# A change to a kernel

A Trainium2 kernel in raw Bass. Each change is traced through the code before it is run; then its result is given, and at the end why.

## The inputs

The reference program's inputs, by name, type and shape:

~~~text
x: float32 [16, 256, 256]
ctx_512: float32 [16, 256, 128]
L0_attn_Wq: float32 [256, 256]
L0_attn_Wk: float32 [256, 256]
L0_attn_Wv: float32 [256, 256]
L0_attn_lambda_params: float32 [4]
L0_attn_g1: float32 [256]
L0_attn_g2: float32 [16]
L0_attn_g3: float32 [256]
L0_attn_W1: float32 [256, 256]
L0_attn_W2: float32 [256, 256]
L0_xattn_Wq: float32 [256, 256]
L0_xattn_bq: float32 [256]
L0_xattn_Wk: float32 [128, 256]
L0_xattn_bk: float32 [256]
L0_xattn_Wv: float32 [128, 256]
L0_xattn_bv: float32 [256]
L0_ffn_wi: float32 [1024, 256]
L0_ffn_bi: float32 [1024]
L0_ffn_wo: float32 [256, 1024]
L0_ffn_bo: float32 [256]
L0_ffn_lora_A: float32 [8, 16, 256]
L0_ffn_lora_B: float32 [8, 1024, 16]
L0_ffn_gate_w: float32 [8, 256]
L0_ffn_gate_b: float32 [8]
~~~

## The kernel

This version passes the check below. Parts that the changes do not touch are left out, as marked.

~~~python
from contextlib import ExitStack
import numpy as np
import concourse.bass as bass
from concourse import mybir
F32 = mybir.dt.float32
F32R = mybir.dt.float32r
BF16 = mybir.dt.bfloat16
ALU = mybir.AluOpType
ACT = mybir.ActivationFunctionType
AX_X = mybir.AxisListType.X
P = 128
UNITS = 16
T = 256
TT = T // P
D = 256
KD = D // P
H, HD = 16, 16
GT = P // H
GROUPS = T // GT
# ... lines 20 to 27 left out
SLOT_FULL = 16 * (UNITS // 2)
class Unit:
    def __init__(self, pair, offset, least):
        self.pair, self.offset = pair, offset
        self.index = 2 * pair + offset
        self.slot = offset % 2
        self.turn = pair + offset // 2
        self.least = least
    def has(self, back):
        return self.least >= back
    def before(self, back):
        return Unit(self.pair, self.offset - back, self.least - back)
def nth(u, per_unit, k, loops=0):
    return u.index * per_unit + (k + loops * UNITS * per_unit)
def landed(u, dmas=1, loops=0):
    return u.turn * (16 * dmas) + 16 * dmas + loops * SLOT_FULL * dmas
def over_units(eng, units, stages):
    last = max(lag for lag, _ in stages)
    deepest = 4 if last <= 2 else 6
    assert last + 2 <= deepest and units % 2 == 0
    def step(t, pair=None):
        for lag, emit in stages:
            if pair is not None:
                emit(Unit(pair, t - lag, deepest - lag))
            elif 0 <= t - lag < units:
                emit(Unit(0, t - lag, t - lag))
    for t in range(deepest):
        step(t)
    with eng.Fori(deepest // 2, units // 2) as pair:
        for t in range(2):
            step(t, pair)
    for t in range(units, units + last):
        step(t)
def decoder(nc, x, ctx_512, Wq, Wk, Wv, lam, g1, g2, g3, W1, W2,
            xWq, xbq, xWk, xbk, xWv, xbv, wi, bi, wo, bo, lora_A, lora_B, gate_w, gate_b, out):
    assert x.shape == (UNITS, T, D)
    with ExitStack() as ctx:
        names = set()
        def sb(name, shape, dt=F32, where=ctx):
            return where.enter_context(nc.sbuf_tensor(name, shape, dt))
        def sem(name):
            assert name not in names
            names.add(name)
            return ctx.enter_context(nc.semaphore(name))
        bank = [ctx.enter_context(nc.psum_tensor(f"bank{i}", [P, 512], F32)) for i in range(8)]
# ... lines 73 to 83 left out
        gwT = pair("gwT", [P, KD, P])
        identf = sb("identf", [P, P])
        identb = sb("identb", [P, P], BF16)
        g1c = sb("g1c", [P, KD])
# ... lines 88 to 94 stand in the diff
        bqbk = sb("bqbk", [P, 1])
        bqk = sb("bqk", [P, 1])
        qfac = sb("qfac", [P, 1])
        slotmask = sb("slotmask", [P, GT])
        tril = sb("tril", [P, EX, EX])
        mhalf = sb("mhalf", [P, GROUPS])
        qkv_d = nc.dram_tensor("qkv_scratch", (3, UNITS, T, D), F32).ap()
        w_d = nc.dram_tensor("attn_scratch", (UNITS, T, D), F32).ap()
        x1_d = nc.dram_tensor("x1_scratch", (UNITS, T, D), F32).ap()
        x2_d = nc.dram_tensor("x2_scratch", (UNITS, T, D), F32).ap()
# ... lines 105 to 107 left out
        with ExitStack() as a:
            n_in = sb("n_in", [P, 2, D], F32, a)
            nat = {"q": n_in}
            for key in ("k", "v", "w1", "w2", "xq"):
                nat[key] = sb("n_" + key, [P, 2, D], F32, a)
# ... lines 113 to 124 left out
            g2raw = sb("g2raw", [P, H, HD], F32, a)
# ... lines 126 to 131 left out
        s_w = {k: sem("w_" + k) for k in ("early", "late", "small")}
# ... lines 133 to 151 left out
        with ExitStack() as a:
            xin = sb("xin", [P, 2, TT, D], F32, a)
            a_st = sb("a_st", [P, 2, TT, 6], F32, a)
            a_mv = sb("a_mv", [P, 2, TT, 2], F32, a)
            a_ve = sb("a_ve", [P, 2, TT], F32, a)
            a_rs = sb("a_rs", [P, 2, TT], F32, a)
            a_xn = sb("a_xn", [P, 2, TT, D], F32, a)
            a_xT = [pair(f"a_xT{i}", [P, KD, T], a) for i in range(2)]
            a_neg = sb("a_neg", [P, 2, 512], F32, a)
            a_exp = sb("a_exp", [P, 2, 512], F32, a)
            a_elu = sb("a_elu", [P, 2, 512], F32, a)
            a_out = sb("a_out", [P, 2, TT, 3 * D], F32, a)
        a_qk, a_v, a_negd, a_expd = sem("a_qk"), sem("a_v"), sem("a_negd"), sem("a_expd")
        a_elud, a_fin, a_vcopy = sem("a_elud"), sem("a_fin"), sem("a_vcopy")
        with ExitStack() as a:
            h_k = sb("h_k", [P, 2, 512], F32, a)
            h_v = sb("h_v", [P, 2, 512], F32, a)
            h_q = sb("h_q", [P, 2, 512], F32, a)
# ... lines 170 to 185 stand in the diff
            m_x = sb("m_x", [P, 2, TT, D], F32, a)
            m_sq = sb("m_sq", [P, TT, D], F32, a)
            m_ss = sb("m_ss", [P, TT * H], F32, a)
            m_ms = sb("m_ms", [P, TT * H], F32, a)
            m_rh = sb("m_rh", [P, TT * H], F32, a)
# ... lines 191 to 236 left out
        c_cnhi, c_cnlo = sem("c_cnhi"), sem("c_cnlo")
        c_u, c_uhi, c_ulo = sem("c_u"), sem("c_uhi"), sem("c_ulo")
        c_s, c_mxd, c_mrd, c_nbd, c_pd, c_invd = sem("c_s"), sem("c_mxd"), sem("c_mrd"), sem("c_nbd"), sem("c_pd"), sem("c_invd")
        c_pturned, c_phi, c_plo = sem("c_pturned"), sem("c_phi"), sem("c_plo")
# ... lines 241 to 246 stand in the diff
            f_ve = sb("f_ve", [P, 2, TT], F32, a)
            f_rs = sb("f_rs", [P, 2, TT], F32, a)
            f_xn = sb("f_xn", [P, 2, TT, D], F32, a)
            f_xT = [pair(f"f_xT{i}", [P, KD, T], a) for i in range(2)]
# ... lines 251 to 272 left out
            f_h2 = sb("f_h2", [P, 2, 512], F32, a)
            f_hs = sb("f_hs", [P, 2, 512], F32, a)
            f_hT = [pair(f"f_hT{i}", [P, FT, T], a) for i in range(2)]
            f_y = sb("f_y", [P, 2, TT, D], F32, a)
# ... lines 277 to 283 stand in the diff
        def blocks(key, rows, k):
            return [nat[key][:, m, k * P:(k + 1) * P] for m in rows]
        jobs = []
        for k in range(KD):
# ... lines 288 to 290 left out
        for key, dst in (("w1", w1T), ("w2", w2T)):
            jobs.append((blocks(key, (0, 1), 0) + blocks(key, (0, 1), 1), dst, None, None))
# ... lines 293 to 296 left out
        for j in range(0, FT, 2):
            jobs.append((blocks("wo", (0, 1), j) + blocks("wo", (0, 1), j + 1), woT, ("rows", j), None))
# ... lines 299 to 303 left out
        def target(part, at):
            if at is None:
                return part[:, :, :].rearrange("p a b -> p (a b)")
            if at[0] == "rows":
                return part[:, at[1]:at[1] + 2, :].rearrange("p a b -> p (a b)")
# ... lines 309 to 315 stand in the diff
            eng.sem_inc(s_passed, 1)
        def flat(ap):
            return ap.rearrange("p a b -> p (a b)")
        block = ctx.enter_context(nc.Block())
        @block.sync
        def _(sp):
            loads = [(nat["q"][:, m, :], Wq.rearrange("(h e) f -> e h f", e=HD)[8 * m:8 * m + 8]) for m in range(2)]
            loads += [(nat[k], w.rearrange("(m p) f -> p m f", p=P)) for k, w in
                      (("k", Wk), ("v", Wv), ("w1", W1), ("w2", W2), ("xq", xWq), ("xk", xWk), ("xv", xWv))]
            for dst, src in loads:
                sp.dma_start(dst if len(dst.shape) < 3 else dst[:, :, :], src).then_inc(s_w["early"], 16)
            small = [(g1c[:, :], g1.rearrange("(k p) -> p k", p=P)),
# ... lines 328 to 334 stand in the diff
                     (bqc[:, :], xbq.rearrange("(k p) -> p k", p=P)),
                     (bkc[:, :], xbk.rearrange("(k p) -> p k", p=P))]
            for dst, src in small:
                sp.dma_start(dst, src, allow_slow_non_contiguous=True).then_inc(s_w["small"], 16)
# ... lines 339 to 344 left out
            for dst, src in late:
                sp.dma_start(dst, src).then_inc(s_w["late"], 16)
            assert (len(loads), len(small), len(late)) == (N_EARLY, N_SMALL, N_LATE)
            sp.wait_ge(s_foldlo, 3)
            sp.wait_ge(s_wlo, len(jobs))
            def load_x(u):
                if u.has(2):
                    sp.wait_ge(ln_norm, nth(u, 1, -1, 0))
                apart(sp)
                sp.dma_start(xin[:, u.slot], x_t[u.index]).then_inc(ln_in[u.slot], 16)
            def store_qkv(u):
                sp.wait_ge(a_fin, nth(u, 2 * 3, 6))
                sp.wait_ge(a_vcopy, nth(u, 1, 1))
                for s in range(3):
                    sp.dma_start(tiles(qkv_d[s])[u.index],
                                 a_out[:, u.slot, :, s * D:(s + 1) * D]).then_inc(a_stored[u.slot], 16)
            over_units(sp, UNITS, [(0, load_x), (2, store_qkv)])
            for i in range(2):
                sp.wait_ge(a_stored[i], 3 * SLOT_FULL)
            def regroup(u, s):
                return qkv_d[s, u.index].rearrange("(g t) (h e) -> t h g e", t=GT, e=HD)
            def load_kv(u):
                if u.has(2):
                    sp.wait_ge(h_part["k"][3], nth(u, 1, -1))
                    sp.wait_ge(h_part["v"][3], nth(u, 1, -1))
                apart(sp)
                for dst, s, landing in ((h_k, 1, h_kin), (h_v, 2, h_vin)):
                    sp.dma_start(dst[:, u.slot].rearrange("p (g e) -> p g e", e=HD), regroup(u, s)).then_inc(landing[u.slot], 16)
            def load_q(u):
                if u.has(2):
                    sp.wait_ge(h_part["q"][3], nth(u, 1, -1))
                apart(sp)
                sp.dma_start(h_q[:, u.slot].rearrange("p (g e) -> p g e", e=HD), regroup(u, 0)).then_inc(h_qin[u.slot], 16)
            def store_w(u):
                sp.wait_ge(h_wd, nth(u, 1, 1))
# ... lines 380 to 386 stand in the diff
                if u.has(2):
                    sp.wait_ge(m_n1d, nth(u, 1, -1))
                    sp.wait_ge(m_xad, nth(u, 1, -1))
                apart(sp)
                sp.dma_start(m_w[:, u.slot], tiles(w_d)[u.index]).then_inc(m_in[u.slot], 16)
                sp.dma_start(m_x[:, u.slot], x_t[u.index]).then_inc(m_in[u.slot], 16)
            def store_x1(u):
                sp.wait_ge(m_yd, nth(u, 1, 1))
                apart(sp)
                sp.dma_start(x1_t[u.index], m_y[:, u.slot]).then_inc(stored[u.slot], 16)
            over_units(sp, UNITS, [(0, load_w), (2, store_x1)])
            for i in range(2):
                sp.wait_ge(stored[i], 2 * SLOT_FULL)
            def load_xc(u):
                if u.has(2):
                    sp.wait_ge(c_xbd, nth(u, 1, -1))
                    apart(sp)
                    sp.wait_ge(ln_norm, nth(u, 1, -1, 1))
                    apart(sp)
                    sp.wait_ge(c_cnlo, nth(u, 1, -1))
                    apart(sp)
                    sp.wait_ge(c_cturned, nth(u, 1, -1))
                apart(sp)
                sp.dma_start(c_x[:, u.slot], x1_t[u.index]).then_inc(ln_in[u.slot], 16)
                sp.dma_start(c_c[:, u.slot], ctx_t[u.index]).then_inc(c_cin[u.slot], 16)
            def store_x2(u):
                sp.wait_ge(c_yd, nth(u, 2, 2))
                apart(sp)
                sp.dma_start(x2_t[u.index], c_y[:, u.slot]).then_inc(stored[u.slot], 16)
# ... lines 416 to 421 stand in the diff
                    apart(sp)
                    sp.wait_ge(f_xbd, nth(u, 1, -1))
                apart(sp)
                sp.dma_start(f_x[:, u.slot], x2_t[u.index]).then_inc(ln_in[u.slot], 16)
            def store_out(u):
                sp.wait_ge(f_yd, nth(u, 2, 2))
                apart(sp)
                sp.dma_start(out_t[u.index], f_y[:, u.slot]).then_inc(stored[u.slot], 16)
            over_units(sp, UNITS, [(0, load_x2), (4, store_out)])
            for i in range(2):
                sp.wait_ge(stored[i], 4 * SLOT_FULL)
        def product(pe, acc, left, right, first=True, last=True, skip=False):
            for n, (a, b) in enumerate(((1, 0), (0, 1), (0, 0))):
# ... lines 435 to 438 left out
        def _(pe):
            pe.wait_ge(s_const, 1)
            pe.wait_ge(s_w["early"], 16 * N_EARLY)
            for n, (blks, _, _, _) in enumerate(jobs):
                if n == EARLY:
                    pe.wait_ge(s_w["late"], 16 * N_LATE)
                if n >= 4:
                    pe.wait_ge(s_stage, n - 3)
                for i, b in enumerate(blks):
# ... lines 448 to 471 left out
            def turn(dst, tile):
                for k in range(KD):
                    for i in range(TT):
                        ins = pe.transpose(dst[:, k * T + i * P:k * T + (i + 1) * P],
# ... lines 476 to 501 left out
            over_units(pe, UNITS, [(2, project), (1, turn_x)])
            pe.wait_ge(a_elud, 2 * UNITS)
            pe.wait_ge(a_vcopy, UNITS)
            PAIRS = [(2, 0), (0, 2), (1, 1), (1, 0), (0, 1), (0, 0)]
            def grouped(acc, wide, parts):
# ... lines 507 to 529 stand in the diff
                if u.has(2):
                    pe.wait_ge(m_lo, nth(u, 1, -1))
                turn(bank[u.slot], m_a2[:, u.slot]).then_inc(m_turned, 1)
            def hidden(u):
# ... lines 534 to 552 left out
            over_units(pe, UNITS, [(2, hidden), (1, turn_attn), (2, mixed)])
            pe.wait_ge(m_yd, UNITS)
            def turn_cx(u):
                pe.wait_ge(c_cin[u.slot], landed(u))
# ... lines 557 to 605 left out
            over_units(pe, UNITS, [(2, scores), (1, turn_cx), (2, turn_p), (2, value), (1, queries), (2, crossed)])
            pe.wait_ge(c_yd, 2 * UNITS)
# ... lines 608 to 612 left out
            def adapters_in(u):
# ... lines 614 to 617 left out
                for n, w in enumerate((gwT, laT)):
# ... lines 619 to 682 left out
            over_units(pe, UNITS, [(2, adapters_in), (3, hidden_a), (2, turn_logits), (4, fed(0)),
                                   (3, hidden_b), (2, turn_masks), (1, turn_f), (4, fed(1))])
        @block.scalar
        def _(act):
            act.wait_ge(s_w["small"], 16 * N_SMALL)
            for n, (blks, _, _, k) in enumerate(jobs):
# ... lines 689 to 692 left out
                act.activation(stage[:, n % 2, 0:width], bank[n % 4][:, 0:width], ACT.Copy,
                               scale=g1c[:, k:k + 1] if k is not None else 1.0).then_inc(s_stage, 1)
            act.wait_ge(s_fold, 1)
            act.activation(flat(xqT[:, :, :]), bank[4][:, :], ACT.Copy).then_inc(s_foldc, 1)
            act.activation(flat(xkT[:, :, :]), bank[5][:, 0:2 * C], ACT.Copy).then_inc(s_foldc, 1)
            act.wait_ge(s_lam, 1)
            act.activation(lexp[:, :], lprod[:, :], ACT.Exp).then_inc(s_lamexp, 1)
            act.wait_ge(s_foldm, 1)
            act.activation(flat(mT[0][:, :, :]), bank[6][:, 0:2 * C], ACT.Copy).then_inc(s_folde, 1)
            act.activation(wbkrow[:, :], bank[7][:, 0:D], ACT.Copy).then_inc(s_folde, 1)
            act.activation(bqbk[:, :], bank[7][:, D:D + 1], ACT.Copy).then_inc(s_folde, 1)
            act.activation(bqk[:, :], bank[7][:, D + 8:D + 9], ACT.Copy).then_inc(s_folde, 1)
            act.activation(xwv[0][:, :], nat["xv"][:, 0, :], ACT.Copy).then_inc(s_folde, 1)
            act.wait_ge(s_foldlo, 3)
            act.wait_ge(s_wlo, len(jobs))
            def a_split(u):
                act.wait_ge(ln_turned, nth(u, 1, 1, 0))
                if u.has(2):
                    act.wait_ge(a_v, nth(u, 1, -1))
                act.activation(flat(a_xT[u.slot][0][:, :, :]), bank[4 * u.slot][:, :], ACT.Copy).then_inc(ln_hi, 1)
            def a_exps(u):
                for i in range(TT):
                    b = bank[4 * u.slot + 1 + i]
                    act.wait_ge(a_qk, nth(u, 2, i + 1))
                    act.activation(a_neg[:, i], b[:, :], ACT.Relu, scale=-1.0).then_inc(a_negd, 1)
                    act.wait_ge(a_negd, nth(u, 2, i + 1))
                    if u.has(1):
                        act.wait_ge(a_elud, nth(u, 2, i - 1))
                    act.activation(a_exp[:, i], a_neg[:, i], ACT.Exp, scale=-1.0).then_inc(a_expd, 1)
                act.wait_ge(a_v, nth(u, 1, 1))
                if u.has(2):
                    act.wait_ge(a_stored[u.slot], u.turn * 48)
                act.activation(a_out[:, u.slot, :, 2 * D:3 * D],
                               bank[4 * u.slot + 3][:, :].rearrange("p (i d) -> p i d", i=TT),
                               ACT.Copy).then_inc(a_vcopy, 1)
            over_units(act, UNITS, [(2, a_exps), (1, a_split)])
            for i in range(2):
                act.wait_ge(a_stored[i], 3 * SLOT_FULL)
            def part1(key, dst, src):
                act.activation(dst[:, 0], src, ACT.Copy).then_inc(h_part[key][0], 1)
            def part2(u, key, dst, r):
                act.wait_ge(h_part[key][1], nth(u, 1, 1))
                act.activation(dst[:, 1], h_r[:, r], ACT.Copy).then_inc(h_part[key][2], 1)
# ... lines 736 to 742 stand in the diff
                    act.wait_ge(h_kv, nth(u, 1, -1))
                part1("v", h_vp[:, u.slot], h_v[:, u.slot])
                part2(u, "k", h_kp, 0)
                part2(u, "v", h_vp[:, u.slot], 1)
# ... lines 747 to 767 stand in the diff
                act.wait_ge(m_in[u.slot], landed(u, 2))
                if u.has(1):
                    act.wait_ge(m_ssd, nth(u, 1, 0))
                act.activation(flat(m_sq[:, :, :]), flat(m_w[:, u.slot]), ACT.Square).then_inc(m_sqd, 1)
# ... lines 772 to 778 left out
            def m_split(u):
# ... lines 780 to 782 left out
                act.activation(flat(m_aT[u.slot][0][:, :, :]), bank[u.slot][:, :], ACT.Copy).then_inc(m_hi, 1)
# ... lines 784 to 788 left out
            over_units(act, UNITS, [(1, m_squares), (2, m_gelus), (1, m_squares3), (1, m_split)])
            for i in range(2):
                act.wait_ge(stored[i], 2 * SLOT_FULL)
            def c_context(u):
# ... lines 793 to 795 left out
                act.activation(c_cT[u.slot][0][:, :], bank[1][:, 0:T], ACT.Copy).then_inc(c_chi, 1)
            def c_split(u):
# ... lines 798 to 800 left out
                act.activation(flat(c_xT[u.slot][0][:, :, :]), bank[0][:, :], ACT.Copy).then_inc(ln_hi, 1)
            def c_exps(u):
# ... lines 803 to 806 left out
                for i in range(TT):
                    act.activation(c_p[:, i], bank[3][:, i * T:(i + 1) * T], ACT.Exp, bias=c_nb[:, i:i + 1],
                                   accum_out=c_sum[:, i:i + 1]).then_inc(c_pd, 1)
            def c_psplit(u):
# ... lines 811 to 813 left out
                act.activation(flat(c_pT[0][:, :, :]), bank[4][:, :], ACT.Copy).then_inc(c_phi, 1)
            def c_osplit(u):
# ... lines 816 to 818 left out
                act.activation(c_oT[0][:, :], bank[5][:, 0:T], ACT.Copy).then_inc(c_ohi, 1)
            over_units(act, UNITS, [(1, c_context), (2, c_exps), (1, c_split), (2, c_psplit), (2, c_osplit)])
            for i in range(2):
                act.wait_ge(stored[i], 3 * SLOT_FULL)
            def f_split(u):
# ... lines 824 to 826 left out
                act.activation(flat(f_xT[u.slot][0][:, :, :]), bank[0][:, :], ACT.Copy).then_inc(ln_hi, 1)
            def f_adapters(u):
# ... lines 829 to 831 left out
                act.activation(f_lT[:, :], bank[1][:, 0:T], ACT.Copy).then_inc(f_lTd, 1)
                if u.has(2):
                    act.wait_ge(f_adm, nth(u, 3, -3))
                act.activation(f_a[:, u.slot], bank[1][:, T:2 * T], ACT.Copy).then_inc(f_ad_, 1)
            def f_exps(u):
# ... lines 837 to 839 left out
                act.activation(flat(f_ex[:, :, :]), flat(f_sh[:, :, :]), ACT.Exp).then_inc(f_exd, 1)
            def relus(u, j, ready, out_slot, done, back):
                act.wait_ge(ready, nth(u, 4, j + 1))
                if j >= 2 or u.has(1):
                    act.wait_ge(f_hsd, nth(u, 4, j - 1))
                for c in range(2):
                    f = 2 * j + c
                    ins = act.activation(out_slot[:, j % 2, c * T:(c + 1) * T], bank[4 + j][:, c * T:(c + 1) * T],
                                         ACT.Relu, bias=bic[:, f:f + 1])
                ins.then_inc(done, 1)
# ... lines 850 to 859 left out
            over_units(act, UNITS, [(2, f_adapters), (3, relus_a), (2, f_exps), (3, relus_b), (1, f_split)])
        @block.vector
        def _(dve):
# ... lines 863 to 865 left out
            dve.wait_ge(s_w["small"], 16 * N_SMALL)
            dve.tensor_tensor(lprod[:, :], lamt[:, 0:4:2], lamt[:, 1:4:2], ALU.mult).then_inc(s_lam, 1)
            dve.wait_ge(s_small, 1)
            for k in range(2):
                ins = dve.tensor_scalar(bkwide[:, k, :], onesw[:, :], bkc[:, k:k + 1], None, ALU.mult)
            ins.then_inc(s_small, 1)
            for h in range(H):
                dve.tensor_scalar(g2row[:, h, :], g2raw[:, 0, :], 1.0 - LAMBDA_INIT, None, ALU.mult)
            for n, (blks, dst, at, k) in enumerate(jobs):
                width = len(blks) * P
                dve.wait_ge(s_stage, n + 1)
                dve.tensor_copy(target(dst[0], at), stage[:, n % 2, 0:width]).then_inc(s_whi, 1)
                if n % 2:
                    dve.wait_ge(s_whi, n + 1)
                    dve.wait_ge(s_wlo, n)
                    dve.tensor_tensor(target(dst[1], at), stage[:, n % 2, 0:width],
                                      target(dst[0], at).bitcast(F32), ALU.subtract).then_inc(s_wlo, 1)
            dve.wait_ge(s_lamexp, 1)
            dve.tensor_tensor(ldiff[:, :], lexp[:, 1:2], lexp[:, 0:1], ALU.subtract).then_inc(s_lam, 1)
            dve.wait_ge(s_lam, 2)
            dve.tensor_scalar(qfac[:, :], ldiff[:, :], LAMBDA_INIT, HEAD_SCALE, ALU.subtract, ALU.mult).then_inc(s_foldlo, 1)
            dve.wait_ge(s_folde, 5)
            dve.tensor_tensor(flat(mT[1][:, :, :]), bank[6][:, 0:2 * C], flat(mT[0][:, :, :]).bitcast(F32),
                              ALU.subtract).then_inc(s_foldlo, 1)
            dve.tensor_tensor(xwv[1][:, :], nat["xv"][:, 0, :], xwv[0][:, :].bitcast(F32), ALU.subtract).then_inc(s_foldlo, 1)
            dve.wait_ge(s_foldlo, 3)
            dve.wait_ge(s_wlo, len(jobs))
            def moments(u, loops, src, st, mv):
                dve.wait_ge(ln_in[u.slot], landed(u, 1, loops))
                for i in range(TT):
                    ins = dve.bn_stats(st[:, u.slot, i, :], src[:, u.slot, i, :])
                ins.then_inc(ln_stats, 1)
                dve.wait_ge(ln_stats, nth(u, 1, 1, loops))
                apart(dve)
# ... lines 900 to 902 left out
            def normalise(u, loops, src, mv, rs, dst):
                dve.wait_ge(ln_rstd, nth(u, 1, 1, loops))
                for i in range(TT):
                    ins = dve.tensor_scalar(dst[:, u.slot, i, :], src[:, u.slot, i, :], mv[:, u.slot, i, 0:1],
                                            rs[:, u.slot, i:i + 1], ALU.subtract, ALU.mult)
                ins.then_inc(ln_norm, 1)
            def low(u, hi_done, hi, lo, src, done, loops=0):
                dve.wait_ge(hi_done, nth(u, 1, 1, loops))
                dve.tensor_tensor(lo, src, hi.bitcast(F32), ALU.subtract).then_inc(done, 1)
# ... lines 912 to 920 left out
            def a_elus(u):
                for i in range(TT):
                    dve.wait_ge(a_expd, nth(u, 2, i + 1))
                    if u.has(1):
                        dve.wait_ge(a_fin, nth(u, 6, 3 * i - 3))
                    dve.scalar_tensor_tensor(out=a_elu[:, i], in0=bank[4 * u.slot + 1 + i][:, :], scalar=0.0,
                                             in1=a_exp[:, i], op0=ALU.max, op1=ALU.add).then_inc(a_elud, 1)
            over_units(dve, UNITS, [(1, a_moments), (2, a_elus), (1, a_normalise), (1, a_low)])
            for i in range(2):
                dve.wait_ge(a_stored[i], 3 * SLOT_FULL)
            def rest(u, key, src, dst, r):
                dve.wait_ge(h_part[key][0], nth(u, 1, 1))
                if u.has(1):
                    dve.wait_ge(h_part[key][3], nth(u, 1, 0))
                dve.tensor_tensor(h_r[:, r], src, dst[:, 0], ALU.subtract).then_inc(h_part[key][1], 1)
# ... lines 936 to 967 stand in the diff
                dve.wait_ge(m_sqd, nth(u, 1, 1))
                if u.has(1):
                    dve.wait_ge(m_msd, nth(u, 1, 0))
                dve.tensor_reduce(m_ss[:, :], m_sq[:, :, :].rearrange("p i (h e) -> p (i h) e", e=HD),
                                  AX_X, ALU.add).then_inc(m_ssd, 1)
            def m_heads(u):
                dve.wait_ge(m_rhd, nth(u, 1, 1))
                wide = m_rh[:, :].rearrange("p (n o) -> p n o", o=1).broadcast_to([P, TT * H, HD])
                dve.tensor_tensor(m_n1[:, :, :].rearrange("p i (h e) -> p (i h) e", e=HD),
                                  m_w[:, u.slot].rearrange("p i (h e) -> p (i h) e", e=HD), wide, ALU.mult).then_inc(m_n1d, 1)
# ... lines 978 to 980 left out
                for i in range(TT):
                    ins = dve.tensor_tensor(m_at[:, i], m_n1[:, i], g2row[:, :, :].rearrange("p h e -> p (h e)"), ALU.mult)
                ins.then_inc(m_atd, 1)
            def m_third(u):
                dve.wait_ge(m_r3d, nth(u, 1, 1))
                dve.wait_ge(m_s3d, nth(u, 2, 2))
                for i in range(TT):
                    ins = dve.scalar_tensor_tensor(out=m_t3[:, i], in0=m_at[:, i], scalar=m_r3[:, i:i + 1],
                                                   in1=g3row[:, :], op0=ALU.mult, op1=ALU.mult)
# ... lines 990 to 992 left out
            def m_gsplit(u):
# ... lines 994 to 999 left out
                dve.tensor_tensor(lo, m_g[:, u.slot], hi.bitcast(F32), ALU.subtract).then_inc(m_glo, 1)
# ... lines 1001 to 1006 left out
            over_units(dve, UNITS, [(1, m_sums), (2, m_gsplit), (1, m_heads), (1, m_third), (1, m_low), (2, m_residual)])
# ... lines 1008 to 1023 left out
            def c_usplit(u):
# ... lines 1025 to 1029 left out
                dve.scalar_tensor_tensor(out=c_uT[u.slot][1][:, :], in0=bank[2][:, 0:T], scalar=bqk[:, 0:1],
                                         in1=c_uT[u.slot][0][:, :].bitcast(F32), op0=ALU.add,
                                         op1=ALU.subtract).then_inc(c_ulo, 1)
            def c_max(u):
# ... lines 1034 to 1042 left out
                dve.scalar_tensor_tensor(out=c_nb[:, :], in0=c_r[:, u.slot], scalar=bqbk[:, 0:1], in1=c_mr[:, :],
                                         op0=ALU.add, op1=ALU.subtract).then_inc(c_nbd, 1)
# ... lines 1045 to 1050 left out
            def c_residual(u):
# ... lines 1052 to 1056 left out
                for i in range(TT):
                    dve.scalar_tensor_tensor(out=c_y[:, u.slot, i], in0=bank[6 + u.slot][:, i * D:(i + 1) * D],
                                             scalar=c_inv[:, i:i + 1], in1=c_xb[:, u.slot, i],
                                             op0=ALU.mult, op1=ALU.add).then_inc(c_yd, 1)
            over_units(dve, UNITS, [(1, c_moments), (2, c_max), (1, c_clow), (1, c_normalise), (2, c_plow),
# ... lines 1062 to 1076 left out
                ins.then_inc(chain["sem"], 1)
                dve.wait_ge(chain["sem"], nth(u, LINKS, chain["n"]))
            def f_shift(u):
                chain["n"] = 0
                dve.wait_ge(f_lturned, nth(u, 1, 1))
                link(u, dve.tensor_tensor(f_lg[:, :, :], bank[1][:, 0:TT * P].rearrange("p (i e) -> p i e", i=TT)[:, :, 0:EX],
                                          gbrow[:, :].rearrange("p (o e) -> p o e", o=1).broadcast_to([P, TT, EX]), ALU.add))
                link(u, dve.tensor_reduce(f_mx[:, :], f_lg[:, :, :], AX_X, ALU.max))
                dve.tensor_tensor(f_sh[:, :, :], f_lg[:, :, :],
                                  f_mx[:, :].rearrange("p (i o) -> p i o", o=1).broadcast_to([P, TT, EX]),
                                  ALU.subtract).then_inc(f_top1, 1)
            def f_rank(u):
# ... lines 1089 to 1091 left out
                ins = dve.tensor_tensor(f_sc[:, :, :], f_ex[:, :, :],
                                        f_iv[:, :].rearrange("p (i o) -> p i o", o=1).broadcast_to([P, TT, EX]), ALU.mult)
                link(u, ins)
                for i in range(TT):
                    mine = f_sc[:, i, :].rearrange("p (e o) -> p e o", o=1).broadcast_to([P, EX, EX])
                    other = f_sc[:, i, :].rearrange("p (o j) -> p o j", o=1).broadcast_to([P, EX, EX])
# ... lines 1098 to 1100 left out
                for i in range(TT):
                    ins = dve.tensor_tensor(f_eq[:, i], f_eq[:, i], tril[:, :, :], ALU.mult)
# ... lines 1103 to 1110 left out
                for m in range(2):
                    for i in range(TT):
                        ins = dve.tensor_scalar(f_m[:, m, i],
                                                f_rk[:, i, :].rearrange("p (e o) -> p e o", o=1).broadcast_to([P, EX, R]),
                                                float(m), None, ALU.is_equal)
                    ins.then_inc(f_md, 1)
                link(u, dve.scalar_tensor_tensor(out=flat(f_top[:, :, :]), in0=flat(f_rk[:, :, :]), scalar=1.5,
                                                 in1=flat(f_sc[:, :, :]), op0=ALU.is_lt, op1=ALU.mult))
# ... lines 1119 to 1121 left out
                if u.has(1):
                    dve.wait_ge(f_bod, nth(u, 1, 0))
                link(u, dve.tensor_scalar(f_vs2[:, :], f_vs[:, u.slot], 2.0, None, ALU.mult))
                assert chain["n"] == LINKS
                dve.memset(f_iv[:, 0:1], 0.0).then_inc(f_top2, 1)
            def f_masked(u):
# ... lines 1128 to 1131 left out
                for m in range(2):
                    dve.tensor_tensor(f_ad[:, m], f_a[:, u.slot], bank[2][:, m * T:(m + 1) * T], ALU.mult).then_inc(f_adm, 1)
                dve.wait_ge(f_adm, nth(u, 3, 2))
                dve.tensor_tensor(f_ad[:, 1], f_ad[:, 1], f_ad[:, 0], ALU.subtract).then_inc(f_adm, 1)
# ... lines 1136 to 1141 left out
                dve.tensor_tensor(lo, flat(f_ad[:, :, :]), hi.bitcast(F32), ALU.subtract).then_inc(f_adlo, 1)
            def hidden_split(j):
                def emit(u):
# ... lines 1145 to 1150 left out
                    dve.tensor_tensor(lo, f_hs[:, j % 2], hi.bitcast(F32), ALU.subtract).then_inc(f_hlo, 1)
# ... lines 1152 to 1156 left out
            def f_residual(i):
                def emit(u):
                    dve.wait_ge(f_vkd, nth(u, 1, 1))
                    dve.wait_ge(f_o, nth(u, 2, i + 1))
                    if i == 0:
                        dve.wait_ge(f_xbd, nth(u, 1, 1))
                        if u.has(2):
                            dve.wait_ge(stored[u.slot], u.turn * 16 + 3 * SLOT_FULL)
                    dve.scalar_tensor_tensor(out=f_y[:, u.slot, i], in0=bank[3][:, i * D:(i + 1) * D],
                                             scalar=f_vk[:, u.slot, i:i + 1], in1=f_xb[:, u.slot, i],
                                             op0=ALU.mult, op1=ALU.add).then_inc(f_yd, 1)
                return emit
            over_units(dve, UNITS, [(1, f_moments), (3, f_keep), (2, f_shift), (3, hidden_split(0)), (1, f_normalise),
# ... lines 1170 to 1173 left out
        def _(pool):
            pool.memset(identf[:, :], 0.0).then_inc(s_cleared, 1)
            pool.memset(tril[:, :, :], 1.0).then_inc(s_cleared, 1)
            pool.memset(slotmask[:, :], 1.0).then_inc(s_cleared, 1)
# ... lines 1178 to 1182 left out
            pool.affine_select(out=slotmask[:, :], in_=slotmask[:, :], compare_op=ALU.is_ge, fill=0.0, base=0,
                               pattern=[[-H, GT]], channel_multiplier=1).then_inc(s_cleared, 1)
            pool.wait_ge(s_cleared, 4)
            pool.affine_select(out=slotmask[:, :], in_=slotmask[:, :], compare_op=ALU.is_gt, fill=0.0, base=H,
                               pattern=[[H, GT]], channel_multiplier=-1)
            pool.wait_ge(s_const, 1)
            pool.tensor_copy(identb[:, :], identf[:, :])
            for n, (blks, dst, at, k) in enumerate(jobs):
                if n % 2 == 0:
# ... lines 1192 to 1195 left out
                    pool.tensor_tensor(target(dst[1], at), stage[:, n % 2, 0:width],
                                       target(dst[0], at).bitcast(F32), ALU.subtract).then_inc(s_wlo, 1)
            pool.wait_ge(s_foldlo, 3)
            pool.wait_ge(s_wlo, len(jobs))
            def rstd(u, step_sem, ready, src, scale, add, tmp, out_ap, width, done, loops=0):
                pool.wait_ge(*ready)
                apart(pool)
                pool.tensor_scalar(tmp, src, scale, add, ALU.mult, ALU.add).then_inc(step_sem, 1)
                pool.wait_ge(step_sem, nth(u, 1, 1, loops))
                pool.tensor_tensor(out_ap, tmp, mhalf[:, 0:width], ALU.pow).then_inc(done, 1)
            def a_rstds(u):
# ... lines 1207 to 1210 left out
            def a_final(u):
                for i in range(TT):
                    pool.wait_ge(a_elud, nth(u, 2, i + 1))
                    if i == 0 and u.has(2):
                        pool.wait_ge(a_stored[u.slot], u.turn * 48)
                    apart(pool)
# ... lines 1217 to 1229 stand in the diff
                rest(u, "v", h_v[:, u.slot], h_vp[:, u.slot], 1)
# ... lines 1231 to 1238 stand in the diff
                if u.has(1):
                    pool.wait_ge(m_n1d, nth(u, 1, 0))
                rstd(u, m_msd, (m_ssd, nth(u, 1, 1)), m_ss[:, :], 1.0 / HD, RMS_EPS, m_ms[:, :], m_rh[:, :], TT * H, m_rhd)
            def m_rthird(u):
# ... lines 1243 to 1254 left out
            over_units(pool, UNITS, [(1, m_rheads), (1, m_rthird), (1, m_sum)])
# ... lines 1256 to 1262 left out
            def c_natural(u):
                pool.wait_ge(c_cin[u.slot], landed(u))
# ... lines 1265 to 1267 left out
                apart(pool)
                pool.tensor_scalar(hi, flat(c_c[:, u.slot]), 1.0, 0.0, ALU.mult, ALU.add).then_inc(c_cnhi, 1)
                pool.wait_ge(c_cnhi, nth(u, 1, 1))
                pool.tensor_tensor(lo, flat(c_c[:, u.slot]), hi.bitcast(F32), ALU.subtract).then_inc(c_cnlo, 1)
            def c_products(u):
# ... lines 1273 to 1275 left out
                for i in range(TT):
                    ins = pool.tensor_tensor(c_rr[:, i], c_xn[:, u.slot, i], wbkrow[:, :], ALU.mult)
# ... lines 1278 to 1280 left out
                pool.wait_ge(ln_in[u.slot], landed(u, 1, 1))
# ... lines 1282 to 1284 left out
            over_units(pool, UNITS, [(1, c_rstds), (1, c_natural), (1, c_products)])
# ... lines 1286 to 1300 left out
            def f_bias(u):
                pool.wait_ge(f_top2, nth(u, 1, 1))
                apart(pool)
                for i in range(TT):
                    ins = pool.tensor_scalar(f_bo[:, i], borow[:, :], f_vs2[:, i:i + 1], 0.0, ALU.mult, ALU.add)
                ins.then_inc(f_bod, 1)
                pool.wait_ge(f_bod, nth(u, 1, 1))
                pool.wait_ge(ln_in[u.slot], landed(u, 1, 2))
# ... lines 1309 to 1314 stand in the diff
        "L0_attn_g2", "L0_attn_g3", "L0_attn_W1", "L0_attn_W2", "L0_xattn_Wq", "L0_xattn_bq", "L0_xattn_Wk",
        "L0_xattn_bk", "L0_xattn_Wv", "L0_xattn_bv", "L0_ffn_wi", "L0_ffn_bi", "L0_ffn_wo", "L0_ffn_bo",
        "L0_ffn_lora_A", "L0_ffn_lora_B", "L0_ffn_gate_w", "L0_ffn_gate_b"]
def kernel(**inputs):
# ... lines 1319 to 1332 left out
~~~

## The check

Each version is built for the chip and then run in the instruction-level simulator with its race detector on. The run must end, and the outputs must be finite and agree with the reference within bounds. A version can fail by a data race, a semaphore race, a deadlock, NaN or inf, wrong values, a read of memory that it has not written, or a refusal by the build. The simulator fills memory that was never written with NaN and refuses most reads of bytes that still belong to an earlier tile. The race detector takes semaphore waits and drains, with what follows from them, as order. Queue order serves between TensorE's matmuls and transposes, except in the row-tile case below; on another engine it does not order a compute instruction's write after an earlier compute instruction's read, whatever the distance. It also counts as data races, when nothing orders them, two engines on one PSUM bank and 32-partition quadrant, reads included; two matmuls from different row tiles of one tiling mode into one bank and quadrant; and two Pool instructions in which different Q7 cores both read or both write the same 16 partitions, the cores being counted from each operand's start partition. A wait on an engine's compute instruction covers its earlier compute instructions. Most reads of SBUF or PSUM bytes last written under another tensor's name are refused, padding included.

## Change 1, to the kernel above

~~~diff
--- before.py
+++ after.py
@@ -88,7 +88,6 @@
         g2row = sb("g2row", [P, H, HD])
         g3row = sb("g3row", [P, D])
         bvrow = sb("bvrow", [P, D])
-        borow = sb("borow", [P, D])
         gbrow = sb("gbrow", [P, EX])
         bic = sb("bic", [P, FT])
         wbkrow = sb("wbkrow", [P, D])
@@ -170,16 +169,18 @@
             h_kp = sb("h_kp", [P, 3, 512], BF16, a)
             h_qp = sb("h_qp", [P, 3, 512], BF16, a)
             h_vp = sb("h_vp", [P, 2, 3, 512], BF16, a)
-            h_mp = sb("h_mp", [P, 3, 512], BF16, a)
-            h_r = sb("h_r", [P, 4, 512], F32, a)
-            h_kd = sb("h_kd", [P, 2, 3, GROUPS, GT, HD], BF16, a)
-            h_qd = sb("h_qd", [P, 2, 3, GROUPS, GT, HD], BF16, a)
+            h_mp = sb("h_mp", [P, 2, 3, 512], BF16, a)
+            h_r = sb("h_r", [P, 3, 512], F32, a)
             h_w = sb("h_w", [P, 512], F32, a)
+            h_wide = sb("h_wide", [P, 2, 2, 3, GT, 512], BF16, a)
+            h_kd, h_qd = h_wide[:, 0], h_wide[:, 1]
         h_kin = [sem(f"h_kin{i}") for i in range(2)]
         h_vin = [sem(f"h_vin{i}") for i in range(2)]
         h_qin = [sem(f"h_qin{i}") for i in range(2)]
         h_part = {k: [sem(f"h_{k}_{s}") for s in ("p1", "rest", "p2", "p3")] for k in "kvqm"}
-        h_kdd, h_qdd = sem("h_kdd"), sem("h_qdd")
+        h_zeroed = sem("h_zeroed")
+        h_kdd = [sem(f"h_kdd{i}") for i in range(2)]
+        h_qdd = [sem(f"h_qdd{i}") for i in range(2)]
         h_kv, h_out, h_wd = sem("h_kv"), sem("h_out"), sem("h_wd")
         with ExitStack() as a:
             m_w = sb("m_w", [P, 2, TT, D], F32, a)
@@ -241,6 +242,7 @@
         c_o, c_ohi, c_olo = sem("c_o"), sem("c_ohi"), sem("c_olo")
         c_f, c_yd = sem("c_f"), sem("c_yd")
         with ExitStack() as a:
+            borow = sb("borow", [P, D], F32, a)
             f_x = sb("f_x", [P, 2, TT, D], F32, a)
             f_st = sb("f_st", [P, 2, TT, 6], F32, a)
             f_mv = sb("f_mv", [P, 2, TT, 2], F32, a)
@@ -277,7 +279,7 @@
         f_la, f_lTd, f_ad_, f_lturned = sem("f_la"), sem("f_lTd"), sem("f_acopied"), sem("f_lturned")
         f_top1, f_exd, f_top2, f_vsd, f_md = sem("f_top1"), sem("f_exd"), sem("f_top2"), sem("f_vsd"), sem("f_md")
         f_mT, f_adm, f_adhi, f_adlo = sem("f_mT"), sem("f_adm"), sem("f_adhi"), sem("f_adlo")
-        f_bod, f_vs2d, f_xbd = sem("f_bod"), sem("f_vs2d"), sem("f_xbd")
+        f_bod, f_xbd = sem("f_bod"), sem("f_xbd")
         f_base, f_more = sem("f_base"), sem("f_more")
         f_h1d, f_h2d, f_hsd, f_hhi, f_hlo = sem("f_h1d"), sem("f_h2d"), sem("f_hsd"), sem("f_hhi"), sem("f_hlo")
         f_vkd, f_o, f_yd = sem("f_vkd"), sem("f_o"), sem("f_yd")
@@ -309,7 +311,7 @@
             if at[0] == "flat":
                 return part[:, at[1]:at[1] + 512]
             return part[:, at[0], at[1]:at[2]]
-        N_EARLY, N_SMALL, N_LATE = 9, 10, 12
+        N_EARLY, N_SMALL, N_LATE = 9, 9, 12
         f_chain = sem("f_chain")
         s_passed = sem("waits_passed")
         def apart(eng):
@@ -328,7 +330,6 @@
                      (lamt[:, :], lam.rearrange("(a n) -> a n", a=1).broadcast_to([P, 4])),
                      (g3row[:, :], g3.rearrange("(a n) -> a n", a=1).broadcast_to([P, D])),
                      (bvrow[:, :], xbv.rearrange("(a n) -> a n", a=1).broadcast_to([P, D])),
-                     (borow[:, :], bo.rearrange("(a n) -> a n", a=1).broadcast_to([P, D])),
                      (gbrow[:, :], gate_b.rearrange("(a n) -> a n", a=1).broadcast_to([P, EX])),
                      (g2raw[:, 0, :], g2.rearrange("(a n) -> a n", a=1).broadcast_to([P, HD])),
                      (bic[:, :], bi.rearrange("(k p) -> p k", p=P)),
@@ -380,7 +381,24 @@
                 apart(sp)
                 sp.dma_start(w_d[u.index].rearrange("(g t) (h e) -> t h g e", t=GT, e=HD),
                              h_w[:, :].rearrange("p (g e) -> p g e", e=HD)).then_inc(stored[u.slot], 16)
-            over_units(sp, UNITS, [(0, load_kv), (1, load_q), (3, store_w)])
+            def spread(u, wide, parts, landing):
+                for t in range(GT):
+                    rows = slice(t * H, (t + 1) * H)
+                    sp.dma_start(wide[rows, u.slot, :, t, :], parts[rows]).then_inc(landing[u.slot], 16)
+            def spread_k(u):
+                sp.wait_ge(h_part["k"][3], nth(u, 1, 1))
+                if u.has(2):
+                    sp.wait_ge(h_kv, nth(u, 1, -1))
+                apart(sp)
+                spread(u, h_kd, h_kp, h_kdd)
+            def spread_q(u):
+                sp.wait_ge(h_part["q"][3], nth(u, 1, 1))
+                if u.has(2):
+                    sp.wait_ge(h_out, nth(u, 1, -1))
+                apart(sp)
+                spread(u, h_qd, h_qp, h_qdd)
+            sp.wait_ge(h_zeroed, UNITS)
+            over_units(sp, UNITS, [(0, load_kv), (0, load_q), (2, spread_q), (1, spread_k), (4, store_w)])
             for i in range(2):
                 sp.wait_ge(stored[i], 1 * SLOT_FULL)
             def load_w(u):
@@ -416,6 +434,7 @@
             over_units(sp, UNITS, [(0, load_xc), (2, store_x2)])
             for i in range(2):
                 sp.wait_ge(stored[i], 3 * SLOT_FULL)
+            sp.dma_start(borow[:, :], bo.rearrange("(a n) -> a n", a=1).broadcast_to([P, D])).then_inc(s_w["small"], 16)
             def load_x2(u):
                 if u.has(2):
                     sp.wait_ge(ln_norm, nth(u, 1, -1, 2))
@@ -507,23 +526,23 @@
                 for g in range(GROUPS):
                     for n, (a, b) in enumerate(PAIRS):
                         ins = pe.matmul(acc[:, g * HD:(g + 1) * HD],
-                                        wide[:, a, g].rearrange("p t e -> p (t e)"),
+                                        wide[:, a, :, g * HD:(g + 1) * HD],
                                         parts[:, b, g * HD:(g + 1) * HD],
                                         start=n == 0, stop=n == len(PAIRS) - 1)
                 return ins
             def heads_kv(u):
-                pe.wait_ge(h_kdd, nth(u, 3, 3))
+                pe.wait_ge(h_kdd[u.slot], landed(u, GT))
                 pe.wait_ge(h_part["v"][3], nth(u, 1, 1))
                 if u.has(2):
                     pe.wait_ge(h_part["m"][1], nth(u, 1, -1))
                 grouped(bank[u.slot], h_kd[:, u.slot], h_vp[:, u.slot]).then_inc(h_kv, 1)
             def heads_out(u):
-                pe.wait_ge(h_qdd, nth(u, 3, 3))
+                pe.wait_ge(h_qdd[u.slot], landed(u, GT))
                 pe.wait_ge(h_part["m"][3], nth(u, 1, 1))
                 if u.has(2):
                     pe.wait_ge(h_wd, nth(u, 1, -1))
-                grouped(bank[2 + u.slot], h_qd[:, u.slot], h_mp).then_inc(h_out, 1)
-            over_units(pe, UNITS, [(3, heads_out), (2, heads_kv)])
+                grouped(bank[2 + u.slot], h_qd[:, u.slot], h_mp[:, u.slot]).then_inc(h_out, 1)
+            over_units(pe, UNITS, [(2, heads_kv), (3, heads_out)])
             pe.wait_ge(h_wd, UNITS)
             def turn_attn(u):
                 pe.wait_ge(m_a2d, nth(u, 1, 1))
@@ -736,7 +755,7 @@
             def kv_parts(u):
                 act.wait_ge(h_kin[u.slot], landed(u))
                 if u.has(1):
-                    act.wait_ge(h_kdd, nth(u, 3, 0))
+                    act.wait_ge(h_kdd[u.before(1).slot], landed(u.before(1), GT))
                 part1("k", h_kp, h_k[:, u.slot])
                 act.wait_ge(h_vin[u.slot], landed(u))
                 if u.has(2):
@@ -747,21 +766,21 @@
             def q_parts(u):
                 act.wait_ge(h_qin[u.slot], landed(u))
                 if u.has(1):
-                    act.wait_ge(h_qdd, nth(u, 3, 0))
+                    act.wait_ge(h_qdd[u.before(1).slot], landed(u.before(1), GT))
                 part1("q", h_qp, h_q[:, u.slot])
-                part2(u, "q", h_qp, 2)
+                part2(u, "q", h_qp, 0)
             def m_parts(u):
                 act.wait_ge(h_kv, nth(u, 1, 1))
-                if u.has(1):
-                    act.wait_ge(h_out, nth(u, 1, 0))
-                part1("m", h_mp, bank[u.slot][:, :])
-                part2(u, "m", h_mp, 3)
+                if u.has(2):
+                    act.wait_ge(h_out, nth(u, 1, -1))
+                part1("m", h_mp[:, u.slot], bank[u.slot][:, :])
+                part2(u, "m", h_mp[:, u.slot], 2)
             def w_copy(u):
                 act.wait_ge(h_out, nth(u, 1, 1))
                 if u.has(1):
                     act.wait_ge(stored[u.before(1).slot], landed(u.before(1)))
                 act.activation(h_w[:, :], bank[2 + u.slot][:, :], ACT.Copy).then_inc(h_wd, 1)
-            over_units(act, UNITS, [(1, kv_parts), (2, q_parts), (3, w_copy), (2, m_parts)])
+            over_units(act, UNITS, [(4, w_copy), (1, kv_parts), (1, q_parts), (2, m_parts)])
             for i in range(2):
                 act.wait_ge(stored[i], 1 * SLOT_FULL)
             def m_squares(u):
@@ -936,32 +955,16 @@
             def part3(u, key, dst, r):
                 dve.wait_ge(h_part[key][2], nth(u, 1, 1))
                 dve.tensor_tensor(dst[:, 2], h_r[:, r], dst[:, 1], ALU.subtract).then_inc(h_part[key][3], 1)
-            def spread(u, key, wide, src, done):
-                for part, ready in enumerate((0, 2, 3)):
-                    dve.wait_ge(h_part[key][ready], nth(u, 1, 1))
-                    for t in range(GT):
-                        ins = dve.tensor_scalar(wide[:, part, :, t, :],
-                                                src[:, part].rearrange("p (g e) -> p g e", e=HD),
-                                                slotmask[:, t:t + 1], None, ALU.mult)
-                    ins.then_inc(done, 1)
-            def spread_k(u):
-                if u.has(2):
-                    dve.wait_ge(h_kv, nth(u, 1, -1))
-                spread(u, "k", h_kd[:, u.slot], h_kp, h_kdd)
-            def spread_q(u):
-                if u.has(2):
-                    dve.wait_ge(h_out, nth(u, 1, -1))
-                spread(u, "q", h_qd[:, u.slot], h_qp, h_qdd)
             def k_part3(u):
                 part3(u, "k", h_kp, 0)
             def q_part3(u):
-                part3(u, "q", h_qp, 2)
+                part3(u, "q", h_qp, 0)
             def m_rest(u):
                 dve.wait_ge(h_kv, nth(u, 1, 1))
-                rest(u, "m", bank[u.slot][:, :], h_mp, 3)
+                rest(u, "m", bank[u.slot][:, :], h_mp[:, u.slot], 2)
             def m_part3(u):
-                part3(u, "m", h_mp, 3)
-            over_units(dve, UNITS, [(2, q_part3), (2, spread_q), (2, m_rest), (1, k_part3), (2, m_part3), (1, spread_k)])
+                part3(u, "m", h_mp[:, u.slot], 2)
+            over_units(dve, UNITS, [(1, k_part3), (1, q_part3), (2, m_rest), (2, m_part3)])
             for i in range(2):
                 dve.wait_ge(stored[i], 1 * SLOT_FULL)
             def m_sums(u):
@@ -1217,13 +1220,20 @@
                     for lo, hi, fac in ((0, P, HEAD_SCALE), (P, D, qfac[:, 0:1]), (D, 2 * D, 1.0)):
                         pool.tensor_scalar(a_out[:, u.slot, i, lo:hi], a_elu[:, i, lo:hi], -1.0, fac,
                                            ALU.add, ALU.mult).then_inc(a_fin, 1)
-            over_units(pool, UNITS, [(1, a_rstds), (2, a_final)])
+            ZEROS = 2 * 2 * 3 * GT * 512 // UNITS
+            wide_flat = h_wide[:, :, :, :, :, :].rearrange("p a s n t c -> p (a s n t c)")
+            def h_zero(u):
+                apart(pool)
+                pool.memset(wide_flat[:, bass.ds(u.index * ZEROS, ZEROS)].bitcast(F32), 0.0).then_inc(h_zeroed, 1)
+            over_units(pool, UNITS, [(1, a_rstds), (2, a_final), (2, h_zero)])
             for i in range(2):
                 pool.wait_ge(a_stored[i], 3 * SLOT_FULL)
             def rest(u, key, src, dst, r):
                 pool.wait_ge(h_part[key][0], nth(u, 1, 1))
-                if u.has(1):
-                    pool.wait_ge(h_part[key][3], nth(u, 1, 0))
+                if key == "q":
+                    pool.wait_ge(h_part["k"][3], nth(u, 1, 1))
+                elif u.has(1):
+                    pool.wait_ge(h_part["q" if key == "k" else "v"][3], nth(u, 1, 0))
                 pool.tensor_tensor(h_r[:, r], src, dst[:, 0], ALU.subtract).then_inc(h_part[key][1], 1)
             def h_rests(u):
                 rest(u, "k", h_k[:, u.slot], h_kp, 0)
@@ -1231,8 +1241,8 @@
                 pool.wait_ge(h_part["v"][2], nth(u, 1, 1))
                 pool.tensor_tensor(h_vp[:, u.slot, 2], h_r[:, 1], h_vp[:, u.slot, 1], ALU.subtract).then_inc(h_part["v"][3], 1)
             def h_qrest(u):
-                rest(u, "q", h_q[:, u.slot], h_qp, 2)
-            over_units(pool, UNITS, [(1, h_rests), (2, h_qrest)])
+                rest(u, "q", h_q[:, u.slot], h_qp, 0)
+            over_units(pool, UNITS, [(1, h_rests), (1, h_qrest)])
             for i in range(2):
                 pool.wait_ge(stored[i], 1 * SLOT_FULL)
             def m_rheads(u):
@@ -1309,6 +1319,7 @@
                 if u.has(2):
                     pool.wait_ge(f_yd, nth(u, 2, -2))
                 pool.tensor_tensor(flat(f_xb[:, u.slot]), flat(f_bo[:, :, :]), flat(f_x[:, u.slot]), ALU.add).then_inc(f_xbd, 1)
+            pool.wait_ge(s_w["small"], 16 * (N_SMALL + 1))
             over_units(pool, UNITS, [(1, f_rstds), (3, f_sums(0)), (3, f_sums(1)), (3, f_sums(2)), (3, f_sums(3)),
                                      (2, f_bias)])
 _INS = ["x", "ctx_512", "L0_attn_Wq", "L0_attn_Wk", "L0_attn_Wv", "L0_attn_lambda_params", "L0_attn_g1",
~~~

### Trace

1. The diff in order.
 - `borow` leaves the persistent buffers and joins the f phase.
 - `h_mp` gains a slot dimension and `h_r` drops to 3 rows. `h_w` is now allocated ahead of a new `h_wide` [P,2,2,3,GT,512] BF16, and `h_kd, h_qd` become views of it.
 - `h_zeroed` is new; `h_kdd`, `h_qdd` become one DMA semaphore per slot; `f_vs2d` goes.
 - `N_SMALL` goes from 10 to 9, and the `borow` load moves after the third store drain.
 - SP gains `spread_k`, `spread_q` and `wait_ge(h_zeroed, UNITS)`, with new lags.
 - PE reads `wide[:, a, :, g*HD:(g+1)*HD]`, waits on `landed(u, GT)`, and swaps its stages.
 - ACT and DVE change waits, `h_r` rows and lags. The DVE spreads go.
 - Pool gains `h_zero` in the a phase, new waits in `rest`, and a wait for `borow`.

2. `borow` count. The small list loses one entry, so 9 agrees with `N_SMALL`. The later DMA takes the semaphore from 144 to 160. ACT and DVE waited for 144 before their first phase, and SP issues this DMA only after all x2 stores. Pool waits for 160 before `f_bias`. Does the load overwrite live c buffers? SP has waited `stored[i]` at 3 * SLOT_FULL, which follows `c_yd` of the last unit. That closes it on the printed lines.

3. Spread shapes. For t = 3, rows 48 to 63 of `h_kp` [16,3,512] go to `wide[48:64, slot, :, 3, :]`, also [16,3,512]. Partitions are in dim 0. Eight DMAs each add 16, so `landed(u, 8)` is 128 at turn 0 and 256 at turn 1. SP issues unit u's k spread on a slot only after `h_kv` of u-2, and its q spread only after `h_out` of u-2, and PE counted the older group in full before that. No mixed count is met.

4. The PE operand. `wide[:, a, :, g*16:(g+1)*16]` is [P, 8, 16] with step 512 in the middle, 128 stationary columns in t-e order as before. The off-slot blocks must be zero, because the mask multiply is gone. Everything then rests on `h_zero`.

5. Deadlock over the h stages. At step t SP runs load_kv(t), load_q(t), spread_q(t-2), spread_k(t-1), store_w(t-4).
 - load_kv(t) needs k part 3 of t-2. That needs ACT kv_parts(t-2), which needs `h_kdd` of t-3, issued at step t-2.
 - ACT q_parts(t-1) needs `h_qdd` of t-2, issued at step t behind loads that need only unit t-2's parts.
 - ACT w_copy(t-4) needs store_w(t-5), issued at step t-1.
 - Pool's k rest of u waits for q part 3 of u-1, whose inputs come earlier.
 - The largest lag 4 gives `deepest` 6, and 4+2 <= 6 holds.
 No cycle appears.

6. `h_r` row 0 is shared by k and q. The q rest waits `h_part["k"][3]` at u+1, so k's row has been consumed. The k rest waits q part 3 of u-1. Row 1 for v waits v part 3 of the previous unit; row 2 is DVE's own, guarded by m part 3. Closed.

7. `h_mp` has two slots. m_parts(u) waits `h_out` of u-2 before it rewrites the slot, and DVE follows ACT through `h_part["m"]`. Closed.

8. `h_zero` size. 2*2*3*8*512 = 49152 elements, over 16 units gives ZEROS = 3072 BF16, or 6144 bytes, or 1536 F32. All 98304 bytes are covered, and a memset on Pool in SBUF is legal. SP waits for 16 before any spread, and PE follows through `h_kdd`.

9. Is `h_wide` free during the a phase? `h_zero` runs inside Pool's a-phase loop, while the a buffers are live. The a `ExitStack` closes before the h one opens, so both start at the same base. Every allocation of both blocks is printed.
 - Bytes per partition in a: xin 4096, a_st 96, a_mv 32, a_ve 16, a_rs 16, a_xn 4096, a_xT 4 * 2048 = 8192, a_neg, a_exp and a_elu 12288 together, a_out 12288. Sum 41120, or 41152 with 32-byte padding.
 - h before `h_wide`: h_k, h_v, h_q 12288; h_kp 3072; h_qp 3072; h_vp 6144; h_mp 6144; h_r 6144; h_w 2048. Sum 38912.
 So `h_wide` begins at base+38912 while `a_out` runs to about base+41120. About 2208 bytes overlap.

10. Which bytes? `a_out` starts near 28864, slot 1 near 35008, and its i = 1 row near 38080. Offset 38912 is 832 bytes in, column 208. Columns 208 to 767 of `a_out[:, 1, 1]` share bytes with the start of `h_wide`, all inside chunk 0, which `h_zero` of unit 0 clears. Later chunks start at 45056, above all a buffers.

11. What orders `h_zero(0)` against unit 1's writes? Pool at t=2 runs a_rstds(1), a_final(0), h_zero(0), the last with only `apart(pool)` before it. ACT at t=3 runs a_exps(1), which ends by writing `a_out[:, 1, :, 512:768]`. Its waits are `a_qk`, `a_negd`, `a_elud` up to unit 0's, and `a_v` of unit 1; with has(2) false there is no `a_stored` wait. `a_v(1)` comes from PE project(1), on inputs normalised with `ln_rstd(1)`, which Pool produced before h_zero(0). Could DVE carry the order? a_elus(1) waits for `a_fin` 3 and 6, all from a_final(0), again before h_zero(0). `h_zeroed` is awaited only by SP after the a phase. The body of project is left out, but nothing printed increments a semaphore after h_zero(0) that reaches ACT's first slot 1 copy. Pool's memset and ACT's copy both write columns 512 to 767 unordered: a data race.

12. What follows if that race were not reported? Pool's a_final(1) and that of each later odd unit write q and k, and ACT's copies write v, over the zeroed chunk. h_zero never returns to it, and the spreads fill only diagonal rows. PE heads_kv(0) would read bytes last written under `a_out`, a refused read, and otherwise wrong products. That is met only in the h phase.

13. Weighing: the spread protocol, counts and shapes hold, and no deadlock is seen. The overlap of `h_wide` with the tail of `a_out` rests on printed sizes and on stack allocation reusing the freed base. The Pool/ACT race over it arises in the a phase at units 0 and 1; the read under another name comes later. The forecast is a data race, with a refused read as the next candidate.

Verdict before the run: it fails with a data race (chance of passing: 6 in 100).

### Result

The version was refused by the build.

~~~text
AssertionError: matmul: the stationary operand (lhsT) lowers to [[49152, 128], [512, 8], [1, 16]], which must be a [K, M] pattern with exactly one free dimension (got 3 dims including the partition dim); slice or rearrange lhsT so its free dims merge (the compiler back end: "RHS AP can only have one free dimension")
  line 55, in over_units: step(t)
  line 53, in step: emit(Unit(0, t - lag, t - lag))
  line 538, in heads_kv: grouped(bank[u.slot], h_kd[:, u.slot], h_vp[:, u.slot]).then_inc(h_kv, 1)
  line 528, in grouped: ins = pe.matmul(acc[:, g * HD:(g + 1) * HD],
~~~

## Trying a fix

The build refuses `lhsT` because its free dimensions `[512, 8], [1, 16]` cannot merge. In `h_wide` t steps 512 elements and a group is 16 columns, so `wide[:, a, :, g * HD:(g + 1) * HD]` keeps two free dimensions; 49152 is only the partition row. The new buffer shape set this off: formerly `p t e` merged into 128 adjacent columns. A repair must store each group's 128 columns together. The DMA can place its 16-element runs there, so the buffer, `spread` and the operand change together. Behind this waits the overlap of steps 9 to 11: `h_wide` starts at 38912, `a_out` ends near 41120, and `h_zero` runs in between. Zeroing must follow both `a_stored` drains.

~~~diff
--- before.py
+++ after.py
@@ -173,5 +173,5 @@
             h_r = sb("h_r", [P, 3, 512], F32, a)
             h_w = sb("h_w", [P, 512], F32, a)
-            h_wide = sb("h_wide", [P, 2, 2, 3, GT, 512], BF16, a)
+            h_wide = sb("h_wide", [P, 2, 2, 3, GROUPS, P], BF16, a)
             h_kd, h_qd = h_wide[:, 0], h_wide[:, 1]
         h_kin = [sem(f"h_kin{i}") for i in range(2)]
@@ -385,5 +385,6 @@
                 for t in range(GT):
                     rows = slice(t * H, (t + 1) * H)
-                    sp.dma_start(wide[rows, u.slot, :, t, :], parts[rows]).then_inc(landing[u.slot], 16)
+                    sp.dma_start(wide[rows, u.slot, :, :, t * HD:(t + 1) * HD],
+                                 parts[rows].rearrange("p n (g e) -> p n g e", e=HD)).then_inc(landing[u.slot], 16)
             def spread_k(u):
                 sp.wait_ge(h_part["k"][3], nth(u, 1, 1))
@@ -527,5 +528,5 @@
                     for n, (a, b) in enumerate(PAIRS):
                         ins = pe.matmul(acc[:, g * HD:(g + 1) * HD],
-                                        wide[:, a, :, g * HD:(g + 1) * HD],
+                                        wide[:, a, g, :],
                                         parts[:, b, g * HD:(g + 1) * HD],
                                         start=n == 0, stop=n == len(PAIRS) - 1)
@@ -1226,7 +1227,9 @@
                 apart(pool)
                 pool.memset(wide_flat[:, bass.ds(u.index * ZEROS, ZEROS)].bitcast(F32), 0.0).then_inc(h_zeroed, 1)
-            over_units(pool, UNITS, [(1, a_rstds), (2, a_final), (2, h_zero)])
+            over_units(pool, UNITS, [(1, a_rstds), (2, a_final)])
             for i in range(2):
                 pool.wait_ge(a_stored[i], 3 * SLOT_FULL)
+            for n in range(UNITS):
+                h_zero(Unit(0, n, n))
             def rest(u, key, src, dst, r):
                 pool.wait_ge(h_part[key][0], nth(u, 1, 1))
~~~

The operand becomes 128 adjacent columns in the old t-e order, and the buffer keeps its 49152 elements, so space and `ZEROS` stand. Both DMA sides are [16, 3, 32, 16]; eight DMAs still make 128 per unit. Zeroing now follows the last `a_out` store, and SP still counts 16. The main risk is code the refused build never reached, such as the `bitcast` of a BF16 slice, or a limit on the four-dimensional DMA. A pass is likelier than not. Chance of passing: 72 in 100.

The patched version passed the check.

The run confirms that the merged operand builds and that the patched version passes, though not on a chip. The patch cures the fault. Moving `h_zero` was not tested alone; it gives up the zeroing's overlap with the a phase. "Zeroing must follow both" drains is too strong: by the sizes in steps 9 and 10 only chunk 0 shares bytes with `a_out`, and only with its slot 1, so only that chunk needed moving, behind the drain of `a_stored[1]`. "must store each group's 128 columns together" is too strong: one constant step would do.

## Why change 1 failed

Outside `perf_mode=DoubleRow`, a matmul's stationary operand may have one free dimension besides the partitions, whatever the order of its elements; for this matmul the rule comes from the message. Two dimensions merge into one when the outer step equals the inner step times the inner count, and here 512 is not 1·16. Before the change the buffer ended in `GROUPS, GT, HD`, where t steps 16 elements, exactly one run of e.

On a chip. The build refuses this version, so no program exists and nothing reaches a chip.

The trace in hindsight. Step 4 went wrong. It wrote the operand out as "[P, 8, 16] with step 512 in the middle, 128 stationary columns in t-e order as before" and went straight to the zeros, never asking whether `matmul` accepts two free dimensions. It assumed that the right element order was enough. The removed line showed the difference: its `rearrange("p t e -> p (t e)")` merged the free dimensions, and the new line had no such merge.

Step 13 then repeated that the "shapes hold", which is false for this operand, and ranked a race first, although a build check is met before any simulation.

Steps 9 to 11 recount correctly: 41120 bytes for the a buffers, 38912 before `h_wide`. The overlap with `a_out` and the unordered writes are a likely second fault, which no run showed. In the patched version the two buffers still share those bytes, but the zeroing comes after the last store of `a_out`.

To carry over. When a change re-lays out a matmul's stationary operand, write its [step, count] list and check that the free dimensions merge into one (outer step equals inner step times inner count), especially where a removed `rearrange` used to do so.
